# Transformer block with attention, clustered feed-forward layer and grouped state-space mixer

A Trainium2 kernel in raw Bass, and a series of changes to it. Each change is traced through the code, then its result is given.

The kernel runs a setup stage, attention, a feed-forward stage masked by clusters, a state-space mixer and the feed-forward stage again one after another over 1024 rows, with weights and activations split into a high and a low part for three-pass matmuls. The mixer goes through 8 groups of 16 heads, taken as 8 pairs: group 0 and group 7 are written out, and `Fori(1, MG - 1)` covers those between. The sync queue loads weights, gpsimd splits them and sums squares, and the tensor engine forms products in PSUM banks 0 and 1 and spreads running sums into banks 2 and 3. The scalar engine applies `tap0`, Silu and Exp, and the vector engine masks, mixes, convolves and gates. Small rings such as `decay[:, a]`, `w_raw` and `wo_hi` are reused, and counting semaphores whose targets are computed from the group and pair numbers order every access.

## The inputs

The reference program's inputs, by name, type and shape:

~~~text
L0_attn_a_x: float32 [4, 256, 512]
L0_attn_a_w_attn: float32 [1536, 512]
L0_attn_a_w_proj: float32 [512, 512]
L0_attn_a_adapter_wte: float32 [10, 512]
L0_attn_a_gating: float32 [1]
L0_attn_b_in_proj_w: float32 [18560, 512]
L0_attn_b_conv_w: float32 [10240, 1, 4]
L0_attn_b_conv_b: float32 [10240]
L0_attn_b_dt_bias: float32 [128]
L0_attn_b_A_log: float32 [128]
L0_attn_b_D: float32 [128]
L0_attn_b_norm_w: float32 [8192]
L0_attn_b_out_w: float32 [512, 8192]
L0_ffn_weight: float32 [512, 512]
L0_ffn_bias: float32 [512]
L0_ffn_centroids: float32 [64, 512]
L0_ffn_assignments: int32 [512]
~~~

## The kernel

This version passes the check below. Parts that the changes do not touch are left out, as marked.

~~~python
from contextlib import ExitStack
import numpy as np
import concourse.bass as bass
from concourse import mybir
F32 = mybir.dt.float32
F32R = mybir.dt.float32r
BF16 = mybir.dt.bfloat16
I32 = mybir.dt.int32
ALU = mybir.AluOpType
ACT = mybir.ActivationFunctionType
AX = mybir.AxisListType
P = 128
B, T, C = 4, 256, 512
ROWS = B * T
NT = ROWS // P
KT = C // P
EPS = 1e-5
MASKED = -1e30
HEADS, HD = 32, 16
SLOT = 32
HG = HEADS // 4
NPRE = 10
PG = 4
NCL = 64
THRESHOLD = 0.01
TEMPERATURE = 0.1
MH, MP, MN, MG, MK = 128, 64, 128, 8, 4
PAIRS = MH // 2 // MG
NXT = MH * MP // P
GHEADS = MH // MG
BLK = 3 * P
GS = MH * MP // MG
# ... lines 33 to 36 left out
def layernorm_stats(nc, dve, x, t, stats, mv, s, base):
    dve.bn_stats(stats[:, t, :], x[:, t, :]).then_inc(s["stat"], 1)
    dve.wait_ge(s["stat"], 2 * (base + t) + 1)
    dve.bn_aggr(mv[:, t, :], stats[:, t, :]).then_inc(s["stat"], 1)
def layernorm_rstd(pool, t, mv, mhalf, s, base):
    pool.wait_ge(s["stat"], 2 * (base + t + 1))
    pool.tensor_scalar(mv[:, t, 1:2], mv[:, t, 1:2], EPS, None, ALU.add).then_inc(s["veps"], 1)
    pool.wait_ge(s["veps"], base + t + 1)
    pool.tensor_tensor(mv[:, t, 1:2], mv[:, t, 1:2], mhalf[:, 0:1], ALU.pow).then_inc(s["rstd"], 1)
class Shared:
    pass
def build_layernorm(nc, sh, ctx, tag, bank0, full, into=None):
# ... lines 49 to 51 left out
    ln.stats = ctx.enter_context(nc.sbuf_tensor(tag + "_stats", [P, NT, 6], F32))
    ln.mv = ctx.enter_context(nc.sbuf_tensor(tag + "_mv", [P, NT, 2], F32))
    ln.xn = ctx.enter_context(nc.sbuf_tensor(tag + "_xn", [P, 2, C], F32))
    ln.hi, ln.lo = into or [ctx.enter_context(nc.sbuf_tensor(tag + name, [P, KT, n * P], F32R))
# ... lines 56 to 58 left out
    def stats_dve(dve, t):
        layernorm_stats(nc, dve, sh.x, t, ln.stats, ln.mv, ln.s, 0)
    def rstd_pool(pool, t):
        layernorm_rstd(pool, t, ln.mv, sh.mhalf, ln.s, 0)
# ... lines 63 to 95 left out
def setup(nc, sh, block, x_in):
    made, xin = sh.sem("setup_made"), sh.x_arrived
    @block.sync
    def _(sp):
        for t in range(NT):
            sp.dma_start(sh.x[:, t, :], x_in[t * P:(t + 1) * P, :]).then_inc(xin[t], 16)
    @block.gpsimd
    def _(pool):
        pool.memset(sh.mhalf[:, :], -0.5).then_inc(made, 1)
        pool.memset(sh.ident[:, :], 0.0).then_inc(made, 1)
        pool.memset(sh.zeros[:, :], 0.0).then_inc(made, 1)
        pool.wait_ge(made, 3)
        pool.affine_select(out=sh.ident[:, :], in_=sh.ident[:, :], compare_op=ALU.not_equal, fill=1.0,
                           base=0, pattern=[[-1, P]], channel_multiplier=1).then_inc(made, 1)
        pool.affine_select(out=sh.mask_qk[:, :], in_=sh.zeros[:, :], compare_op=ALU.is_ge, fill=MASKED,
                           base=0, pattern=[[-1, P]], channel_multiplier=1).then_inc(made, 1)
        pool.affine_select(out=sh.mask_kq[:, :], in_=sh.zeros[:, :], compare_op=ALU.is_ge, fill=MASKED,
                           base=0, pattern=[[1, P]], channel_multiplier=-1).then_inc(made, 1)
        pool.wait_ge(made, 4)
        pool.tensor_copy(sh.ident16[:, :], sh.ident[:, :]).then_inc(made, 1)
        pool.wait_ge(made, 7)
def build_attention(nc, sh, ins):
    with ExitStack() as ctx:
        def sb(name, shape, dt=F32):
            return ctx.enter_context(nc.sbuf_tensor("att_" + name, shape, dt))
# ... lines 121 to 130 left out
        def isb(name, shape, dt=F32):
            return inner.enter_context(nc.sbuf_tensor("att_" + name, shape, dt))
        with inner:
            ln = build_layernorm(nc, sh, inner, "ln1", 6, False)
            NRAW = 2
# ... lines 136 to 154 left out
            def _(sp):
                for n, (c, k) in enumerate(chunks):
                    at_least(sp, w_lo_done, n - NRAW + 1)
                    sp.dma_start(wq_raw[:, n % NRAW, :], ins["w_attn_T"][k * P:(k + 1) * P, c * C:(c + 1) * C])\
                      .then_inc(w_in[n % NRAW], 16)
                sp.wait_ge(made, 7)
                sp.wait_ge(ad_rows, 2)
                for s in range(8):
                    sp.dma_start(av_bd[s * NPRE:(s + 1) * NPRE, :, s, :],
                                 av_rows[:, s:HEADS:8, :]).then_inc(ad_v, 16)
                sp.wait_ge(ad_v, 8 * 16)
            @block.gpsimd
            def _(pool):
# ... lines 168 to 177 left out
                for n, (c, k) in enumerate(chunks):
                    if k == 0 and c < 2:
                        ln.rstd_pool(pool, c)
                    pool.wait_ge(w_hi_done, n + 1)
                    pool.tensor_tensor(wq_lo[:, c, k, :], wq_raw[:, n % NRAW, :], wq_hi[:, c, k, :].bitcast(F32),
                                       ALU.subtract).then_inc(w_lo_done, 1)
# ... lines 184 to 191 left out
            def _(act):
# ... lines 193 to 197 left out
                def split_hi(n):
                    c, k = chunks[n]
                    act.wait_ge(w_in[n % NRAW], 16 * (n // NRAW + 1))
                    act.copy(wq_hi[:, c, k, :], wq_raw[:, n % NRAW, :]).then_inc(w_hi_done, 1)
                def v_out(t):
                    act.wait_ge(proj, 3 * t + 3)
# ... lines 204 to 337 left out
        NI = B * HG
# ... lines 339 to 364 left out
        HALVES = 2
# ... lines 366 to 371 left out
        def _(sp):
            for k in range(KT):
                at_least(sp, wp_lo, k - 1)
                sp.dma_start(w_raw[:, k % 2, :], ins["w_proj_T"][k * P:(k + 1) * P, :]).then_inc(wp_in[k], 16)
        @block.gpsimd
        def _(pool):
            for k in range(KT):
                pool.wait_ge(wp_in[k], 16)
                pool.tensor_copy(w_hi[:, k, :], w_raw[:, k % 2, :]).then_inc(wp_hi, 1)
                pool.wait_ge(wp_hi, k + 1)
                pool.tensor_tensor(w_lo[:, k, :], w_raw[:, k % 2, :], w_hi[:, k, :].bitcast(F32), ALU.subtract)\
                    .then_inc(wp_lo, 1)
        @block.scalar
        def _(act):
            for n in range(4 * B):
                act.wait_ge(q_turned, n + 1)
                act.copy(qT[:, (n // 4) % 2, 4 * (n % 2):4 * (n % 2) + 4, (n % 4 // 2) * P:(n % 4 // 2 + 1) * P],
                         heads_of_bank(ps[:, 6 + n % 2, :])).then_inc(q_out, 1)
            for i in range(n_steps):
                if i < NI:
                    act.wait_ge(scored2, i + 1)
                    at_least(act, pv, i - 1)
                    act.activation(probs[:, i % 2, :, :], ps[:, 0:4, 0:BLK], ACT.Exp).then_inc(exped, 1)
                for stage, t in side.get(i, []):
                    if stage == "a_scores":
                        act.wait_ge(aux_free, first_use[(stage, t)] + 1)
                        act.activation(ea[:, t % 2, :, :], ea[:, t % 2, :, :], ACT.Exp,
                                       scale=4.0 / float(np.sqrt(np.float32(C)))).then_inc(a_exp, 1)
        @block.vector
        def _(dve):
# ... lines 402 to 410 left out
            def run(stage, t):
# ... lines 412 to 452 left out
                elif stage == "y_turn2":
                    src = bank(n).rearrange("p (k c) -> p k c", k=KT)
                    dve.tensor_copy(y_hi[:, t % 2, :, :], src).then_inc(y_hi_done, 1)
                    dve.wait_ge(y_hi_done, t + 1)
                    dve.tensor_tensor(y_lo[:, t % 2, :, :], src, y_hi[:, t % 2, :, :].bitcast(F32), ALU.subtract)\
# ... lines 458 to 470 left out
        def _(pe):
# ... lines 472 to 515 left out
            def values(i):
                b, hg = i // HG, i % HG
                pe.wait_ge(exped, i + 1)
                at_least(pe, pv_out, i - 1)
                for s in range(4):
# ... lines 521 to 578 left out
def build_ffn(nc, sh, ins, tag):
    with ExitStack() as ctx:
        def sb(name, shape, dt=F32):
            return ctx.enter_context(nc.sbuf_tensor(f"{tag}_{name}", shape, dt))
# ... lines 583 to 606 left out
        BANKS = [3, 4, 5, 0, 1]
        block = ctx.enter_context(nc.Block())
        @block.sync
        def _(sp):
            sp.wait_ge(made, 1)
            sp.dma_start(c_raw[:, :, 0:NCL], ins["centroids_T"]).then_inc(c_in, 16)
            sp.dma_start(w_raw[:, :, :], ins["w_ffn_T"].rearrange("(k p) n -> p k n", p=P)).then_inc(w_in, 16)
            sp.dma_start(assigned[:, :], ins["assignments"].partition_broadcast(NCL)).then_inc(misc, 16)
            sp.dma_start(bias[:, :], ins["ffn_bias"].partition_broadcast(P)).then_inc(misc, 16)
        @block.gpsimd
        def _(pool):
            pool.memset(c_raw[:, :, :], 0.0).then_inc(made, 1)
            pool.iota(cluster_id[:, :], pattern=[[0, 1]], base=0, channel_multiplier=1,
                      allow_small_or_imprecise_dtypes=True).then_inc(made, 1)
            for t in range(2):
                ln.rstd_pool(pool, t)
            pool.wait_ge(c_in, 16)
            pool.tensor_copy(c_hi[:, :, :], c_raw[:, :, :]).then_inc(c_done, 1)
            pool.wait_ge(c_done, 1)
            pool.tensor_tensor(c_lo[:, :, :], c_raw[:, :, :], c_hi[:, :, :].bitcast(F32), ALU.subtract)\
                .then_inc(c_done, 1)
            for t in range(2, NT):
                ln.rstd_pool(pool, t)
            for k in range(KT):
                pool.wait_ge(w_hi_done, k + 1)
                pool.tensor_tensor(w_lo[:, k, :], w_raw[:, k, :], w_hi[:, k, :].bitcast(F32), ALU.subtract)\
                    .then_inc(w_lo_done, 1)
        @block.scalar
        def _(act):
            for t in range(NT):
                ln.hi_act(act, t)
                if t >= NT - KT:
                    act.wait_ge(w_in, 16)
                    act.copy(w_hi[:, t - NT + KT, :], w_raw[:, t - NT + KT, :]).then_inc(w_hi_done, 1)
            for half in range(2):
                act.wait_ge(logits, half + 1)
                act.copy(logits_T[:, half * 512:(half + 1) * 512], ps[0:NCL, half, :]).then_inc(logits_out, 1)
            act.wait_ge(sm, 2)
            act.activation(prob[:, :, :], prob[:, :, :], ACT.Exp, scale=1.0 / TEMPERATURE).then_inc(ex, 1)
        @block.vector
        def _(dve):
# ... lines 648 to 677 left out
            dve.wait_ge(sm, 7)
            dve.tensor_scalar(row[:, 3, :], row[:, 0, :], THRESHOLD, None, ALU.is_gt).then_inc(sm, 1)
            dve.wait_ge(best_T, 1)
            dve.tensor_reduce(best_c[:, :], ps[0:NCL, 6, 0:P], AX.X, ALU.max).then_inc(sm, 1)
# ... lines 682 to 686 left out
            dve.wait_ge(masked, 1)
            dve.tensor_tensor(bias_m[:, :], mask[:, :], bias[:, :], ALU.mult).then_inc(masked, 1)
            dve.wait_ge(masked, 2)
            for t in range(NT):
# ... lines 691 to 700 left out
        def _(pe):
# ... lines 702 to 708 left out
            def dense_rows(t):
# ... lines 710 to 714 left out
                three_pass(pe, ps[:, BANKS[t % 5], :],
                           lambda k: (ln.hi[:, k, t * P:(t + 1) * P], ln.lo[:, k, t * P:(t + 1) * P]),
                           lambda k: (w_hi[:, k, :], w_lo[:, k, :])).then_inc(dense, 1)
            for t in range(NT):
                ln.turn_pe(pe, t)
# ... lines 720 to 729 left out
            pe.wait_ge(sm, 6)
            pe.transpose(ps[0:NCL, 6, 0:P], best[:, :], sh.ident[:, :]).then_inc(best_T, 1)
            dense_rows(3)
            pe.wait_ge(sm, 10)
            pe.wait_ge(hot, 2)
            pe.matmul(ps[:, 7, :], chosen[:, :], one_hot[:, :], start=True, stop=True).then_inc(mask_ps, 1)
            for t in range(4, NT):
                dense_rows(t)
LEAD = 5
NEXT = [(kind, k) for k in range(1, PAIRS + 1) for kind in "xg"] + [("b", 0), ("c", 0)]
CONVS = [it for it in NEXT if it[0] != "g"]
RAW = 3
FAR_BELOW = -1e38
WCOLS = len(CONVS) * (MK + 1) + PAIRS
AUX_GROUP = 4 + 2 * PAIRS + 2 * NT + 2
def stream_order():
    tile = {"g": lambda g, k: g * PAIRS + k, "x": lambda g, k: NXT + g * PAIRS + k,
            "b": lambda g, k: 2 * NXT + g, "c": lambda g, k: 2 * NXT + MG + g}
    order = [2 * NXT + 2 * MG, tile["b"](0, 0), tile["c"](0, 0), tile["x"](0, 0), tile["g"](0, 0)]
    for g in range(MG):
        for kind, k in NEXT:
            gg, kk = (g + 1, 0) if kind in "bc" or k == PAIRS else (g, k)
            if gg < MG:
                order.append(tile[kind](gg, kk))
    return order
def build_mixer(nc, sh, ins):
    with ExitStack() as ctx:
        def sb(name, shape, dt=F32):
            return ctx.enter_context(nc.sbuf_tensor("mix_" + name, shape, dt))
# ... lines 759 to 761 left out
        cum_parts = nc.dram_tensor("cum_parts", (3, MH, ROWS), BF16, kind="Internal").ap()
# ... lines 763 to 770 left out
        with ExitStack() as inner:
            def isb(name, shape, dt=F32):
                return inner.enter_context(nc.sbuf_tensor("mdt_" + name, shape, dt))
# ... lines 774 to 785 left out
            def _(sp):
                sp.dma_start(w_raw[:, :, :].rearrange("p k c -> p (k c)"), w_stream[0, :, :]).then_inc(w_in, 16)
                sp.dma_start(head[:, 0:1], ins["dt_bias"].unsqueeze(1)).then_inc(c_in, 16)
                sp.dma_start(head[:, 1:2], ins["A_log"].unsqueeze(1)).then_inc(c_in, 16)
                sp.dma_start(consts[:, :, :], ins["consts"]).then_inc(c_in, 16)
                sp.dma_start(lead_w[:, :], ins["lead_w"]).then_inc(c_in, 16)
                sp.dma_start(norm_w[:, :, :], ins["norm_w"]).then_inc(c_in, 16)
                sp.wait_ge(c_in, 5 * 16)
                for part in range(3):
                    sp.wait_ge(split, (1, 3, 5)[part])
                    sp.dma_start(cum_parts[part, :, :], parts[:, part, :]).then_inc(moved, 16)
                sp.wait_ge(moved, 3 * 16)
            @block.gpsimd
            def _(pool):
                pool.memset(sel[:, :, :], 0.0).then_inc(made, 1)
                pool.memset(ones[:, :], 1.0).then_inc(made, 1)
                pool.wait_ge(w_in, 16)
                pool.tensor_copy(w_hi[:, :, :], w_raw[:, :, :]).then_inc(w_done, 1)
                pool.wait_ge(w_done, 1)
                pool.tensor_tensor(w_lo[:, :, :], w_raw[:, :, :], w_hi[:, :, :].bitcast(F32), ALU.subtract)\
                    .then_inc(w_done, 1)
                for t in range(NT):
                    ln.rstd_pool(pool, t)
                for part in range(3):
                    pool.wait_ge(made, 2 + part)
                    pool.affine_select(out=sel[:, :, :], in_=sel[:, :, :], compare_op=ALU.not_equal, fill=1.0,
                                       base=-part * GHEADS, pattern=[[-1, GHEADS], [0, P]], channel_multiplier=1)\
                        .then_inc(made, 1)
            @block.scalar
            def _(act):
                for t in range(NT):
                    ln.hi_act(act, t)
                act.wait_ge(c_in, 5 * 16)
                act.activation(head[:, 2:3], head[:, 1:2], ACT.Exp).then_inc(ex, 1)
                act.wait_ge(step, 3)
                act.activation(e[:, :], e[:, :], ACT.Exp).then_inc(ex, 1)
            @block.vector
            def _(dve):
# ... lines 824 to 877 left out
            def _(pe):
                for t in range(NT):
                    ln.turn_pe(pe, t)
                pe.wait_ge(w_done, 2)
                for half in range(2):
                    pe.wait_ge(ln.s["lo"], 4 * half + 4)
                    cols = slice(half * 512, (half + 1) * 512)
                    three_pass(pe, ps[:, half, :], lambda k: (w_hi[:, k, :], w_lo[:, k, :]),
                               lambda k: (xnT_hi[:, k, cols], xnT_lo[:, k, cols])).then_inc(proj, 1)
                STEPS = 22
                for n in range(4):
                    pe.wait_ge(step, STEPS)
                    src = (dt, cum)[n // 2]
                    for j in range(4):
                        t = 4 * (n % 2) + j
                        last = pe.transpose(ps[:, 2 + n, j * P:(j + 1) * P], src[:, t * P:(t + 1) * P],
                                            sh.ident[:, :])
                    last.then_inc(turned, 1)
# ... lines 896 to 910 left out
        square = sb("square", [P, ROWS])
        squares = sb("squares", [P, ROWS])
        ones1 = sb("ones1", [P, 1])
        rstd = sb("rstd", [P, NT])
        u = sb("u", [P, NT, C])
        w_arrived, wo_arrived = [sem(f"w_arrived{r}") for r in range(RAW)], [sem(f"wo_arrived{r}") for r in range(2)]
        w_hi_done, w_lo_done = sem("w_hi_done"), sem("w_lo_done")
        wo_scaled, wo_hi_done, wo_lo_done = sem("wo_scaled"), sem("wo_hi_done"), sem("wo_lo_done")
        cum_arrived = sem("cum_arrived")
        ones_made, cur_ready, cur_norm_ready = sem("ones_made"), sem("cur_ready"), sem("cur_norm_ready")
        projected, tapped, convolved = sem("projected"), sem("tapped"), sem("convolved")
        silu_x, silu_g = sem("silu_conv"), sem("silu_gate")
        spread, exped, selected, mixed, y_done = (sem("spread"), sem("exped"), sem("selected"), sem("mixed"),
                                                  sem("y_done"))
        aux, aux_free, x_dt_ready = sem("aux"), sem("aux_free"), sem("x_dt_ready")
        y_skip, y_gated, g_hi_done, g_lo_done = sem("y_skip"), sem("y_gated"), sem("g_hi_done"), sem("g_lo_done")
        squared, summed = sem("squared"), sem("squares_summed")
        rstd_done = sem("rstd_done")
        block = ctx.enter_context(nc.Block())
        def n_product(g, item):
            return LEAD + len(NEXT) * g + NEXT.index(item)
        def n_conv(g, item):
            return LEAD - 2 + len(CONVS) * g + CONVS.index(item)
        def n_gate(g, k):
            return 1 + PAIRS * g + k - 1
# ... lines 936 to 938 left out
        LEAD_AUX = 2
        MISSING = NT + 2
        def n_aux(g, at):
            lacks = 2 if isinstance(g, int) and g == MG else 0
            return LEAD_AUX - MISSING - lacks + AUX_GROUP * g + at
# ... lines 944 to 946 left out
        def bursts_before(g, k):
            return n_aux(g, AUX_B2 + NT) if k < 4 else n_aux(g, AUX_B1 + NT)
        def aux_bank(at):
            return ps[:, 6 + at % 2, :]
        def over_groups(engine, body):
            body(0, True, False)
            with engine.Fori(1, MG - 1) as g:
                body(g, False, False)
            body(MG - 1, False, True)
        def blocks(ap):
            return ap.rearrange("p (a c) -> p a c", c=P)
        def ahead(last):
            n = len(items(last))
            return [(0, j) for j in range(2, n)] + ([] if last else [(1, 0), (1, 1)])
        @block.sync
        def _(sp):
            def load_w(n, at):
                at_least(sp, w_lo_done, n - RAW)
                sp.dma_start(w_raw[:, at % RAW, :], w_stream[bass.ds(n, 1), :, :]).then_inc(w_arrived[at % RAW], 16)
            def load_wo(g, k):
                at_least(sp, wo_lo_done, PAIRS * g + k - 1)
                sp.dma_start(wo_raw[:, k % 2, :], wo_stream[bass.ds(PAIRS * g + k, 1), :, :])\
                    .then_inc(wo_arrived[k % 2], 16)
            def body(g, first, last):
                at_least(sp, spread, GHEADS * g)
                for part in range(3):
                    sp.dma_start(cum[part * GHEADS:(part + 1) * GHEADS, :],
                                 cum_parts[part, bass.ds(GHEADS * g, GHEADS), :]).then_inc(cum_arrived, 16)
                w = ahead(last)
                for k in range(PAIRS):
                    for dg, j in w[2 * k:2 * k + 2]:
                        load_w(LEAD + len(NEXT) * (g + dg) + j, LEAD + j)
                    load_wo(g, k)
                for dg, j in w[2 * PAIRS:]:
                    load_w(LEAD + len(NEXT) * (g + dg) + j, LEAD + j)
            for n in range(1, LEAD + 2):
                load_w(n, n)
            over_groups(sp, body)
        @block.gpsimd
        def _(pool):
            def split_w(n, at, uses):
                if not (isinstance(n, int) and n < 3):
                    pool.wait_ge(projected, 2 * (n - 2))
                pool.wait_ge(w_arrived[at % RAW], 16 * uses)
                raw = w_raw[:, at % RAW, :].rearrange("p (k c) -> p k c", c=P)
                one = ones1[:, 0:1].unsqueeze(2).broadcast_to([P, KT, P])
                pool.tensor_tensor(w_hi[:, at % 2, :, :], raw, one, ALU.mult).then_inc(w_hi_done, 1)
                pool.wait_ge(w_hi_done, n)
                pool.tensor_tensor(w_lo[:, at % 2, :, :], raw, w_hi[:, at % 2, :, :].bitcast(F32),
                                   ALU.subtract).then_inc(w_lo_done, 1)
            def raw_uses(at):
                return at // RAW + (1 if at % RAW else 0)
            def split_ahead(g, dg, j):
                split_w(LEAD + len(NEXT) * (g + dg) + j, LEAD + j, len(NEXT) // RAW * (g + dg) + raw_uses(LEAD + j))
            def split_wo(g, k, first):
                if not (first and k < 4):
                    pool.wait_ge(aux, bursts_before(g, k))
                if k == 0:
                    pool.wait_ge(cur_norm_ready, g + 1)
                pool.wait_ge(wo_arrived[k % 2], 16 * (PAIRS // 2 * g + k // 2 + 1))
                n = PAIRS * g + k + 1
                raw = wo_raw[:, k % 2, :]
                pool.tensor_tensor(raw, raw, cur_norm[:, k:k + 1].broadcast_to([P, C]), ALU.mult).then_inc(wo_scaled, 1)
                pool.wait_ge(wo_scaled, n)
                pool.tensor_tensor(wo_hi[:, k % 4, :], raw, ones1[:, 0:1].broadcast_to([P, C]), ALU.mult)\
                    .then_inc(wo_hi_done, 1)
                pool.wait_ge(wo_hi_done, n)
                pool.tensor_tensor(wo_lo[:, k % 4, :], raw, wo_hi[:, k % 4, :].bitcast(F32),
                                   ALU.subtract).then_inc(wo_lo_done, 1)
            def add_squares(g, k, first):
                if k == 0 and not first:
                    pool.wait_ge(aux, n_aux(g, AUX_CB))
                pool.wait_ge(y_gated, PAIRS * g + k + 1)
                gk = gated[:, k % 2, :]
                if k == 0:
                    pool.tensor_tensor(squares[:, :], gk, gk, ALU.mult).then_inc(summed, 1)
                else:
                    pool.tensor_tensor(square[:, :], gk, gk, ALU.mult).then_inc(squared, 1)
                    pool.wait_ge(summed, PAIRS * g + k)
                    pool.wait_ge(squared, (PAIRS - 1) * g + k)
                    pool.tensor_tensor(squares[:, :], squares[:, :], square[:, :], ALU.add).then_inc(summed, 1)
            def group_rstd(g):
                pool.wait_ge(aux_free, n_aux(g + 1, AUX_CB))
                pool.tensor_tensor(rstd[:, :], rstd[:, :], sh.mhalf[:, 0:1].broadcast_to([P, NT]), ALU.pow)\
                    .then_inc(rstd_done, 1)
            def body(g, first, last):
                pool.tensor_copy(cur_norm[:, :], norm_w[:, bass.ds(g, 1), :].rearrange("p a k -> p (a k)"))\
                    .then_inc(cur_norm_ready, 1)
                if not first:
                    group_rstd(g - 1)
                w = ahead(last)
                for k in range(PAIRS):
                    for a in range(2):
                        for dg, j in w[2 * k + a:2 * k + a + 1]:
                            split_ahead(g, dg, j)
                    split_wo(g, k, first)
                    add_squares(g, k, first)
                for dg, j in w[2 * PAIRS:]:
                    split_ahead(g, dg, j)
            pool.memset(ones1[:, :], 1.0).then_inc(ones_made, 1)
            pool.wait_ge(ones_made, 1)
            for n in range(1, LEAD + 2):
                split_w(n, n, raw_uses(n))
            over_groups(pool, body)
            group_rstd(MG - 1)
        @block.scalar
        def _(act):
            def tap0(n_prod, dst, w, bias):
                for half in range(2):
                    act.wait_ge(projected, 2 * (n_prod - 1) + half + 1)
                    act.activation(dst[:, half * 512:(half + 1) * 512], ps[:, half, :], ACT.Identity,
                                   scale=w, bias=bias).then_inc(tapped, 1)
            def silu_conv(n_cv, dst):
                act.wait_ge(convolved, 6 * (n_cv + 1))
                act.activation(dst, dst, ACT.Silu).then_inc(silu_x, 1)
            def silu_gate(n_prod, dst):
                for half in range(2):
                    act.wait_ge(projected, 2 * (n_prod - 1) + half + 1)
                    act.activation(dst[:, half * 512:(half + 1) * 512], ps[:, half, :], ACT.Silu).then_inc(silu_g, 1)
            def cur_conv(item):
                c = CONVS.index(item)
                return cur[:, c * MK + MK - 1:c * MK + MK], cur[:, len(CONVS) * MK + c:len(CONVS) * MK + c + 1]
            def exps(g, k, a, first):
                head = GHEADS * g + 2 * k + a
                hc = 2 * k + a
                if not (first and hc < 2):
                    act.wait_ge(y_done, head - 1)
                act.wait_ge(selected, head + 1)
                for b in range(B):
                    act.activation(decay[:, a, b, 2 * P:BLK], ps[:, 2 + b // 2, (b % 2) * T + P:(b % 2 + 1) * T],
                                   ACT.Exp, bias=cur_ncum[:, 2 * b, hc:hc + 1])
                for b in range(B):
                    for i in range(2):
                        diag = decay[:, a, b, i * P:(i + 1) * P]
                        last = act.activation(diag, diag, ACT.Exp, bias=cur_ncum[:, 2 * b + i, hc:hc + 1])
                last.then_inc(exped, 1)
            def body(g, first, last):
                act.wait_ge(cur_ready, g + 1)
                for k in range(PAIRS):
                    has_next = not (last and k == PAIRS - 1)
                    buf = (k + 1) % 2
                    exps(g, k, 0, first)
                    if has_next:
                        if not (first and k == 0):
                            act.wait_ge(y_gated, PAIRS * g + k)
                        w, bias = cur_conv(("x", k + 1))
                        tap0(n_product(g, ("x", k + 1)), xT[:, buf, :], w, bias)
                    exps(g, k, 1, first)
                    if has_next:
                        silu_conv(n_conv(g, ("x", k + 1)), xT[:, buf, :])
                        if not (first and k == 0):
                            act.wait_ge(g_lo_done, PAIRS * g + k)
                            act.wait_ge(summed, PAIRS * g + k)
                        silu_gate(n_product(g, ("g", k + 1)), gated[:, buf, :])
                if not last:
                    for kind, dst in (("b", bT), ("c", cT)):
                        w, bias = cur_conv((kind, 0))
                        tap0(n_product(g, (kind, 0)), dst, w, bias)
                    for kind, dst in (("b", bT), ("c", cT)):
                        silu_conv(n_conv(g, (kind, 0)), dst[:, :])
# ... lines 1107 to 1114 left out
        def _(dve):
            def conv_taps(n_cv, dst, w):
                for half in range(2):
                    dve.wait_ge(tapped, 2 * n_cv + half + 1)
                    d = dst[:, half * 512:(half + 1) * 512].rearrange("p (b t) -> p b t", t=T)
                    src = ps[:, half, :].rearrange("p (b t) -> p b t", t=T)
                    for shift in range(1, MK):
                        done = 6 * n_cv + 3 * half + shift
                        if shift > 1:
                            dve.wait_ge(convolved, done - 1)
                        dve.scalar_tensor_tensor(out=d[:, :, shift:T], in0=src[:, :, 0:T - shift],
                                                 scalar=w[:, MK - 1 - shift:MK - shift], in1=d[:, :, shift:T],
                                                 op0=ALU.mult, op1=ALU.add).then_inc(convolved, 1)
            def scale_x(n_use, at, first_head):
                for half in range(2):
                    dve.wait_ge(aux, n_use + half + 1)
                    dtb = dt_rows[:, 4 * half:4 * half + 4, bass.ds(first_head, 2)]
                    dve.tensor_tensor(x_dt[:, 4 * half:4 * half + 4, :].rearrange("p t (h c) -> p t h c", c=MP),
                                      aux_bank(at + half).rearrange("p (t h c) -> p t h c", t=4, c=MP),
                                      dtb.unsqueeze(3).broadcast_to([P, 4, 2, MP]), ALU.mult).then_inc(aux_free, 1)
            def cur_w(item):
                c = CONVS.index(item)
                return cur[:, c * MK:(c + 1) * MK]
            def causal(g, k, a, first):
                head = GHEADS * g + 2 * k + a
                dve.wait_ge(spread, head + 1)
                if not (first and k == 0):
                    dve.wait_ge(y_done, head - 1)
                for half in range(2):
                    last = dve.tensor_tensor(decay[:, a, 2 * half:2 * half + 2, 0:T].rearrange("p b (i c) -> p b i c", c=P),
                                             ps[:, 2 + half, :].rearrange("p (b i c) -> p b i c", i=2, c=P),
                                             sh.mask_kq[:, :].unsqueeze(1).unsqueeze(1).broadcast_to([P, 2, 2, P]),
                                             ALU.min)
                last.then_inc(selected, 1)
            def mix(g, k, a):
                head = GHEADS * g + 2 * k + a
                dve.wait_ge(exped, head + 1)
                dve.tensor_tensor(decay[:, a, :, :], decay[:, a, :, :], cb[:, :, :], ALU.mult).then_inc(mixed, 1)
            def second_burst(g):
                for t in range(NT):
                    dve.wait_ge(aux, n_aux(g + 1, AUX_B2 + t) + 1)
                    dve.tensor_tensor(u[:, t, :], u[:, t, :], aux_bank(AUX_B2 + t), ALU.add).then_inc(aux_free, 1)
            def variance(g):
                for half in range(2):
                    dve.wait_ge(aux, n_aux(g + 1, AUX_VAR + half) + 1)
                    dve.tensor_scalar(rstd[:, 4 * half:4 * half + 4], aux_bank(AUX_VAR + half)[:, 0:4],
                                      1.0 / GS, EPS, ALU.mult, ALU.add).then_inc(aux_free, 1)
            def add_to_x(g):
                dve.wait_ge(rstd_done, g + 1)
                for t in range(NT):
                    dve.scalar_tensor_tensor(out=x[:, t, :], in0=u[:, t, :], scalar=rstd[:, t:t + 1],
                                             in1=x[:, t, :], op0=ALU.mult, op1=ALU.add)
            def body(g, first, last):
                if not first:
                    dve.wait_ge(exped, GHEADS * g)
                    dve.wait_ge(convolved, 6 * n_conv(g, CONVS[0]))
                dve.tensor_copy(cur[:, :], consts[:, bass.ds(g, 1), :].rearrange("p a c -> p (a c)"))
                dve.tensor_copy(cur_ncum[:, :, :], ncum_rows[:, :, bass.ds(GHEADS * g, GHEADS)]).then_inc(cur_ready, 1)
                if not first:
                    second_burst(g - 1)
                    variance(g - 1)
                for b in range(B):
                    dve.wait_ge(aux, n_aux(g, AUX_CB + b) + 1)
                    dve.tensor_copy(cb[:, b, :], aux_bank(AUX_CB + b)[:, 0:BLK]).then_inc(aux_free, 1)
                dve.wait_ge(cur_ready, g + 1)
                dve.wait_ge(aux_free, n_aux(g, AUX_CB + B))
                if not first:
                    add_to_x(g - 1)
                for k in range(PAIRS):
                    has_next = not (last and k == PAIRS - 1)
                    pair = PAIRS * g + k
                    causal(g, k, 0, first)
                    mix(g, k, 0)
                    if has_next:
                        conv_taps(n_conv(g, ("x", k + 1)), xT[:, (k + 1) % 2, :], cur_w(("x", k + 1)))
                    causal(g, k, 1, first)
                    mix(g, k, 1)
                    if k == 4:
                        for t in range(NT):
                            dve.wait_ge(aux, n_aux(g, AUX_B1 + t) + 1)
                            dve.tensor_copy(u[:, t, :], aux_bank(AUX_B1 + t)).then_inc(aux_free, 1)
                    dve.wait_ge(y_done, GHEADS * g + 2 * k + 2)
                    for half in range(2):
                        cols = slice(half * 512, (half + 1) * 512)
                        d_col = len(CONVS) * (MK + 1) + k
                        dve.scalar_tensor_tensor(out=xT[:, k % 2, cols], in0=xT[:, k % 2, cols],
                                                 scalar=cur[:, d_col:d_col + 1], in1=ps[:, 4 + half, :],
                                                 op0=ALU.mult, op1=ALU.add).then_inc(y_skip, 1)
                    dve.wait_ge(silu_g, 2 * pair + 2)
                    dve.wait_ge(y_skip, 2 * pair + 2)
                    dve.tensor_tensor(gated[:, k % 2, :], xT[:, k % 2, :], gated[:, k % 2, :], ALU.mult)\
                        .then_inc(y_gated, 1)
                    if k % 4 == 0 and not (first and k < 4):
                        dve.wait_ge(aux, bursts_before(g, k))
                    dve.wait_ge(y_gated, pair + 1)
                    dve.tensor_copy(g_hi[:, k % 4, :], gated[:, k % 2, :]).then_inc(g_hi_done, 1)
                    dve.wait_ge(g_hi_done, pair + 1)
                    dve.tensor_tensor(g_lo[:, k % 4, :], gated[:, k % 2, :], g_hi[:, k % 4, :].bitcast(F32),
                                      ALU.subtract).then_inc(g_lo_done, 1)
                    if has_next:
                        scale_x(n_aux(g, aux_pair(k)), aux_pair(k), GHEADS * g + 2 * k + 2)
                if not last:
                    for kind, dst in (("b", bT), ("c", cT)):
                        conv_taps(n_conv(g, (kind, 0)), dst, cur_w((kind, 0)))
# ... lines 1219 to 1226 left out
        def _(pe):
            before = [(None, 0)]
            def product(n, at):
                pe.wait_ge(w_lo_done, n)
                for half in range(2):
                    kind, count = before[0]
                    if kind == "conv":
                        pe.wait_ge(convolved, 6 * count + 3 * half + 3)
                    elif kind == "gate":
                        pe.wait_ge(silu_g, 2 * count + half + 1)
# ... lines 1237 to 1242 left out
            def spread_cum(g, k, a, first):
# ... lines 1244 to 1247 left out
                for half in range(2):
                    last = pe.matmul(ps[:, 2 + half, :], sel[:, 2 * k + a, :],
                                     cum[:, half * 512:(half + 1) * 512], start=True, stop=True)
                last.then_inc(spread, 1)
            def turn_x(n_use, at, conv, buf):
                pe.wait_ge(silu_x, conv + 1)
                for half in range(2):
# ... lines 1255 to 1259 left out
                    last.then_inc(aux, 1)
            def out_burst(n_use, at, half_groups):
                pe.wait_ge(g_lo_done, 4 * half_groups)
                pe.wait_ge(wo_lo_done, 4 * half_groups)
                for t in range(NT):
                    at_least(pe, aux_free, n_use + t - 1)
                    cols = slice(t * P, (t + 1) * P)
                    last = three_pass(pe, aux_bank(at + t), lambda s: (g_hi[:, s, cols], g_lo[:, s, cols]),
                                      lambda s: (wo_hi[:, s, :], wo_lo[:, s, :])).then_inc(aux, 1)
            def sum_squares(g):
                pe.wait_ge(summed, PAIRS * (g + 1))
# ... lines 1271 to 1277 left out
            def y_of_pair(g, k, first):
                pair = PAIRS * g + k
                at_least(pe, y_skip, 2 * pair)
                for a in range(2):
                    pe.wait_ge(mixed, GHEADS * g + 2 * k + a + 1)
                    if a == 0:
                        pe.wait_ge(aux_free, x_ready(g, k, first))
                    for b in range(B):
# ... lines 1286 to 1289 left out
                        last = pe.matmul(out[:, P:T], x_dt[:, 2 * b + 1, 64 * a:64 * a + 64], m[:, 1, :],
                                         start=False, stop=True)
                    last.then_inc(y_done, 1)
            def x_ready(g, k, first):
                if k == 0:
                    return LEAD_AUX if first else n_aux(g - 1, aux_pair(PAIRS - 1) + 2)
                return n_aux(g, aux_pair(k - 1) + 2)
            def body(g, first, last):
                if not first:
                    before[0] = ("conv", n_conv(g - 1, CONVS[-1]))
                    out_burst(n_aux(g, AUX_B2), AUX_B2, 2 * g)
                    sum_squares(g - 1)
                pe.wait_ge(silu_x, n_conv(g, CONVS[0]))
                for b in range(B):
                    at_least(pe, aux_free, n_aux(g, AUX_CB + b) - 1)
                    out = aux_bank(AUX_CB + b)
                    t0 = b * T
                    pe.matmul(blocks(out[:, 0:BLK])[:, 0::2, :], bT[:, t0:t0 + P],
                              blocks(cT[:, t0:t0 + T]), start=True, stop=False, skip_group_check=True)
                    pe.matmul(out[:, P:2 * P], bT[:, t0 + P:t0 + T], cT[:, t0 + P:t0 + T], start=False, stop=True,
                              skip_group_check=True).then_inc(aux, 1)
                for k in range(PAIRS):
                    has_next = not (last and k == PAIRS - 1)
                    spread_cum(g, k, 0, first)
                    if has_next:
                        next_product(g, ("x", k + 1))
                    spread_cum(g, k, 1, first)
                    if has_next:
                        next_product(g, ("g", k + 1))
                    if k == 4:
                        out_burst(n_aux(g, AUX_B1), AUX_B1, 2 * g + 1)
                    y_of_pair(g, k, first)
                    if has_next:
                        turn_x(n_aux(g, aux_pair(k)), aux_pair(k), n_conv(g, ("x", k + 1)), (k + 1) % 2)
                if not last:
                    next_product(g, ("b", 0))
                    next_product(g, ("c", 0))
# ... lines 1327 to 1333 left out
def build(nc, ins, out):
    with ExitStack() as ctx:
# ... lines 1336 to 1338 left out
        def sem(name):
            sh.held.append(nc.alloc_semaphore(name=name))
            return sh.held[-1]
        sh.sem = sem
        sb = lambda name, shape, dt=F32: ctx.enter_context(nc.sbuf_tensor(name, shape, dt))
        sh.ps = ctx.enter_context(nc.psum_tensor("ps", [P, 8, 512], F32))
# ... lines 1345 to 1360 left out
            def _(sp):
                for t in range(NT):
                    sp.dma_start(out[t * P:(t + 1) * P, :], sh.x[:, t, :]).then_inc(stored, 16)
                sp.wait_ge(stored, 16 * NT)
# ... lines 1365 to 1394 left out
def kernel(**inputs):
# ... lines 1396 to 1414 left out
    for name, v in arrays.items():
        v = np.ascontiguousarray(v)
        given["in_" + name] = v
        ins[name] = nc.dram_tensor("in_" + name, v.shape, mybir.dt.from_np(v.dtype), kind="ExternalInput").ap()
    out = nc.dram_tensor("out_rows", (ROWS, C), F32, kind="ExternalOutput").ap()
# ... lines 1420 to 1423 left out
~~~

## The check

Each version is built for the chip and then run in the instruction-level simulator with its race detector on. The run must end, and the outputs must be finite and agree with the reference within bounds. A version can fail by a data race (a PSUM bank conflict among them), a semaphore race, a deadlock, NaN or inf, wrong values, a read of memory that it has not written, or a refusal by the build. The simulator fills memory that was never written with NaN and refuses most reads of bytes that still belong to an earlier tile.

## Change 1, to the kernel above

~~~diff
--- before.py
+++ after.py
@@ -1005,13 +1005,12 @@
                     pool.wait_ge(cur_norm_ready, g + 1)
                 pool.wait_ge(wo_arrived[k % 2], 16 * (PAIRS // 2 * g + k // 2 + 1))
                 n = PAIRS * g + k + 1
-                raw = wo_raw[:, k % 2, :]
-                pool.tensor_tensor(raw, raw, cur_norm[:, k:k + 1].broadcast_to([P, C]), ALU.mult).then_inc(wo_scaled, 1)
+                pool.tensor_scalar(wo_raw[:, k % 2, :], wo_raw[:, k % 2, :], cur_norm[:, k:k + 1], None,
+                                   ALU.mult).then_inc(wo_scaled, 1)
                 pool.wait_ge(wo_scaled, n)
-                pool.tensor_tensor(wo_hi[:, k % 4, :], raw, ones1[:, 0:1].broadcast_to([P, C]), ALU.mult)\
-                    .then_inc(wo_hi_done, 1)
+                pool.tensor_copy(wo_hi[:, k % 4, :], wo_raw[:, k % 2, :]).then_inc(wo_hi_done, 1)
                 pool.wait_ge(wo_hi_done, n)
-                pool.tensor_tensor(wo_lo[:, k % 4, :], raw, wo_hi[:, k % 4, :].bitcast(F32),
+                pool.tensor_tensor(wo_lo[:, k % 4, :], wo_raw[:, k % 2, :], wo_hi[:, k % 4, :].bitcast(F32),
                                    ALU.subtract).then_inc(wo_lo_done, 1)
             def add_squares(g, k, first):
                 if k == 0 and not first:
~~~

In `split_wo`, the scaling of `wo_raw` becomes a `tensor_scalar` with `cur_norm` as a per-partition operand, and the product with `ones1` that filled `wo_hi` becomes a `tensor_copy`. Two things are to be checked: whether `wo_hi` and `wo_lo` still hold a correct split of the scaled row, and whether `wo_scaled` and `wo_hi_done` still order each gpsimd write before its next reader.

In `split_wo` the old scaling multiplied `wo_raw` by `cur_norm[:, k:k + 1].broadcast_to([P, C])`, one value per partition repeated over 512 columns. `tensor_scalar` with `ALU.mult` takes the same `[P, 1]` operand and forms the same products in place. The old fill of `wo_hi` multiplied by `ones1`, which holds 1.0; `tensor_copy` hands the same values to the same destination. `wo_lo` is the scaled row minus `wo_hi` read with `.bitcast(F32)`, so any rounding in `wo_hi` returns in the remainder and the split holds.

The count is `n = PAIRS * g + k + 1`, from 1 for the first call to 64 for the last, and each write adds 1 to its own semaphore. `pool.wait_ge(wo_scaled, n)` stands between the scaling and the copy that reads it. `pool.wait_ge(wo_hi_done, n)` stands between the copy and the subtraction. The Trainium skill (GPSIMD Engine Reference) says that consecutive Pool instructions are no barrier between its cores; these two waits give the order, and neither moved.

Verdict: it passes the check.

Result: the version passed the check.

## Change 2, on top of change 1

~~~diff
--- before.py
+++ after.py
@@ -920,6 +920,7 @@
         ones_made, cur_ready, cur_norm_ready = sem("ones_made"), sem("cur_ready"), sem("cur_norm_ready")
         projected, tapped, convolved = sem("projected"), sem("tapped"), sem("convolved")
         silu_x, silu_g = sem("silu_conv"), sem("silu_gate")
+        copied = sem("copied")
         spread, exped, selected, mixed, y_done = (sem("spread"), sem("exped"), sem("selected"), sem("mixed"),
                                                   sem("y_done"))
         aux, aux_free, x_dt_ready = sem("aux"), sem("aux_free"), sem("x_dt_ready")
@@ -984,13 +985,15 @@
             over_groups(sp, body)
         @block.gpsimd
         def _(pool):
+            def apart():
+                pool.wait_ge(ones_made, 1)
             def split_w(n, at, uses):
                 if not (isinstance(n, int) and n < 3):
                     pool.wait_ge(projected, 2 * (n - 2))
                 pool.wait_ge(w_arrived[at % RAW], 16 * uses)
+                apart()
                 raw = w_raw[:, at % RAW, :].rearrange("p (k c) -> p k c", c=P)
-                one = ones1[:, 0:1].unsqueeze(2).broadcast_to([P, KT, P])
-                pool.tensor_tensor(w_hi[:, at % 2, :, :], raw, one, ALU.mult).then_inc(w_hi_done, 1)
+                pool.tensor_copy(w_hi[:, at % 2, :, :], raw).then_inc(w_hi_done, 1)
                 pool.wait_ge(w_hi_done, n)
                 pool.tensor_tensor(w_lo[:, at % 2, :, :], raw, w_hi[:, at % 2, :, :].bitcast(F32),
                                    ALU.subtract).then_inc(w_lo_done, 1)
@@ -998,6 +1001,12 @@
                 return at // RAW + (1 if at % RAW else 0)
             def split_ahead(g, dg, j):
                 split_w(LEAD + len(NEXT) * (g + dg) + j, LEAD + j, len(NEXT) // RAW * (g + dg) + raw_uses(LEAD + j))
+            def select_causal(g, hc):
+                pool.wait_ge(copied, GHEADS * g + hc + 1)
+                apart()
+                view = decay[:, hc % 2, :, 0:2 * P].rearrange("p b (a c) -> p b a c", c=P)
+                pool.affine_select(out=view, in_=view, compare_op=ALU.is_ge, fill=FAR_BELOW, base=0,
+                                   pattern=[[0, B], [0, 2], [1, P]], channel_multiplier=-1).then_inc(selected, 1)
             def split_wo(g, k, first):
                 if not (first and k < 4):
                     pool.wait_ge(aux, bursts_before(g, k))
@@ -1036,6 +1045,7 @@
                 w = ahead(last)
                 for k in range(PAIRS):
                     for a in range(2):
+                        select_causal(g, 2 * k + a)
                         for dg, j in w[2 * k + a:2 * k + a + 1]:
                             split_ahead(g, dg, j)
                     split_wo(g, k, first)
@@ -1070,10 +1080,13 @@
                 hc = 2 * k + a
                 if not (first and hc < 2):
                     act.wait_ge(y_done, head - 1)
-                act.wait_ge(selected, head + 1)
+                act.wait_ge(spread, head + 1)
+                act.activation(decay[:, a, :, 0:T].rearrange("p (h b) c -> p h b c", b=2),
+                               ps[:, 2:4, :].rearrange("p h (b c) -> p h b c", c=T), ACT.Identity).then_inc(copied, 1)
                 for b in range(B):
                     act.activation(decay[:, a, b, 2 * P:BLK], ps[:, 2 + b // 2, (b % 2) * T + P:(b % 2 + 1) * T],
                                    ACT.Exp, bias=cur_ncum[:, 2 * b, hc:hc + 1])
+                act.wait_ge(selected, head + 1)
                 for b in range(B):
                     for i in range(2):
                         diag = decay[:, a, b, i * P:(i + 1) * P]
@@ -1134,17 +1147,6 @@
             def cur_w(item):
                 c = CONVS.index(item)
                 return cur[:, c * MK:(c + 1) * MK]
-            def causal(g, k, a, first):
-                head = GHEADS * g + 2 * k + a
-                dve.wait_ge(spread, head + 1)
-                if not (first and k == 0):
-                    dve.wait_ge(y_done, head - 1)
-                for half in range(2):
-                    last = dve.tensor_tensor(decay[:, a, 2 * half:2 * half + 2, 0:T].rearrange("p b (i c) -> p b i c", c=P),
-                                             ps[:, 2 + half, :].rearrange("p (b i c) -> p b i c", i=2, c=P),
-                                             sh.mask_kq[:, :].unsqueeze(1).unsqueeze(1).broadcast_to([P, 2, 2, P]),
-                                             ALU.min)
-                last.then_inc(selected, 1)
             def mix(g, k, a):
                 head = GHEADS * g + 2 * k + a
                 dve.wait_ge(exped, head + 1)
@@ -1182,11 +1184,9 @@
                 for k in range(PAIRS):
                     has_next = not (last and k == PAIRS - 1)
                     pair = PAIRS * g + k
-                    causal(g, k, 0, first)
                     mix(g, k, 0)
                     if has_next:
                         conv_taps(n_conv(g, ("x", k + 1)), xT[:, (k + 1) % 2, :], cur_w(("x", k + 1)))
-                    causal(g, k, 1, first)
                     mix(g, k, 1)
                     if k == 4:
                         for t in range(NT):
~~~

Causal masking moves from the vector engine to gpsimd: `exps` copies PSUM into `decay`, `select_causal` fills with `FAR_BELOW`, and `split_w` fills `w_hi` by `tensor_copy`. Two things are to be checked: whether `copied` and `selected` order every access to `decay` across the engines, and whether gpsimd can reach each `select_causal` without a cycle of waits through `split_ahead`, `split_wo` and `add_squares`.

Slot `decay[:, a]` returns every second head. `exps` waits for `y_done` at `head - 1`, so the matmuls of `head - 2` have read it. The Identity fills columns 0 to 255 and adds 1 to `copied`. `select_causal` waits for `copied` at `head + 1`, rewrites those columns and adds 1 to `selected`. The off-diagonal Exps write only columns 256 to 383, the diagonal Exps follow `act.wait_ge(selected, head + 1)`, `mix` waits on `exped`, and `y_of_pair` on `mixed`. Every access is ordered.

Pair `k` of group 0 starts with `6 + 2 * k` splits made, and its products are numbers `5 + 2 * k` and `6 + 2 * k`. The `split_ahead` between the selects waits for the first; the preceding `silu_gate` needed `summed` at only `k - 1`, long given. `add_squares` waits for this pair's `y_gated`, which needs no select beyond this pair's two, both issued. From `k = 4`, `split_wo` waits for a burst that the vector engine empties after mixing heads 8 and 9, and both their selects precede that `split_wo`. In later groups `split_wo` below `k = 4` waits for the `AUX_B2` burst and `group_rstd` for `aux_free`; the tensor and vector engines serve both before their pair loops, without a select of that group. No wait closes a circle.

Verdict: it passes the check.

Result: the version passed the check.

## Change 3, on top of change 2

~~~diff
--- before.py
+++ after.py
@@ -1013,10 +1013,12 @@
                 if k == 0:
                     pool.wait_ge(cur_norm_ready, g + 1)
                 pool.wait_ge(wo_arrived[k % 2], 16 * (PAIRS // 2 * g + k // 2 + 1))
+                apart()
                 n = PAIRS * g + k + 1
                 pool.tensor_scalar(wo_raw[:, k % 2, :], wo_raw[:, k % 2, :], cur_norm[:, k:k + 1], None,
                                    ALU.mult).then_inc(wo_scaled, 1)
                 pool.wait_ge(wo_scaled, n)
+                apart()
                 pool.tensor_copy(wo_hi[:, k % 4, :], wo_raw[:, k % 2, :]).then_inc(wo_hi_done, 1)
                 pool.wait_ge(wo_hi_done, n)
                 pool.tensor_tensor(wo_lo[:, k % 4, :], wo_raw[:, k % 2, :], wo_hi[:, k % 4, :].bitcast(F32),
@@ -1168,7 +1170,7 @@
             def body(g, first, last):
                 if not first:
                     dve.wait_ge(exped, GHEADS * g)
-                    dve.wait_ge(convolved, 6 * n_conv(g, CONVS[0]))
+                    dve.wait_ge(tapped, 2 * n_conv(g, CONVS[0]))
                 dve.tensor_copy(cur[:, :], consts[:, bass.ds(g, 1), :].rearrange("p a c -> p (a c)"))
                 dve.tensor_copy(cur_ncum[:, :, :], ncum_rows[:, :, bass.ds(GHEADS * g, GHEADS)]).then_inc(cur_ready, 1)
                 if not first:
~~~

The change adds two `apart()` waits to `split_wo` and makes the vector `body` wait on `tapped` instead of `convolved` before it overwrites `cur`. Two things are to be checked: whether `tapped` at `2 * n_conv(g, CONVS[0])` covers every scalar-engine read of the old `cur`, and whether the last reads of `cur` in `conv_taps` are ordered before the overwrite.

Each half of a `tap0` adds 1 to `tapped`, and in `body` it reads its weight and bias from `cur`. At `g = 1`, `n_conv(g, CONVS[0])` is 3 + 10 = 13, so the wait asks for 26: both halves of convolutions 0 to 12, the last being `("c", 0)` of group 0. The next `tap0` stands behind `act.wait_ge(cur_ready, g + 1)`, which needs the overwrite first. Every scalar-engine read is covered.

`conv_taps` for convolution 12 reads `cur` on the vector engine, and it waits for `tapped` at 26 itself before its second half. The new wait is therefore already met and orders nothing there. The last tap (half 1, shift 3) starts once `convolved` is 77, reads `cur[:, 36:37]` and raises the count to 78. `body(1)` waits for `exped` and `tapped`, both raised by the scalar engine, and then issues `dve.tensor_copy(cur[:, :], ...)` over that column. The Trainium skill (VectorE: DVE Perf Modes) calls the drain between operations no data-visibility fence. The write races with the read; the `apart()` waits sit on gpsimd.

Verdict: it fails with a data race.

Result: the version failed with a data race.

~~~text
RaceCondition: Single-core race (core 0)
WRITE(mix_cur) without proper synchronization with prior op READ(mix_cur) which is DVE instruction #691, but this WRITE is only synchronized with DVE instructions through #690.
Prior Instruction I-7425 : DVE TensorScalarPtr wait:S[mix_convolved]>=77 out=[dt.float32@mix_cT_set+515:[[1024, 128], [256, 2], [1, 253]]] in=[dt.float32@ps_set+512:[[4096, 128], [256, 2], [1, 253]], dt.float32@mix_cur_set+36:[[58, 128], [1, 1]], dt.float32@mix_cT_set+515:[[1024, 128], [256, 2], [1, 253]]] op0=AluOpType.mult reverse0=False op1=AluOpType.add reverse1=False apply_transpose=False is_tensor_scalar_addr=False is_scalar_tensor_tensor=True is_tensor_tensor_scan=False negate_second_output=False  update:S[mix_convolved]++1
[cut]
~~~

## Change 4, on top of change 2

~~~diff
--- before.py
+++ after.py
@@ -991,9 +991,9 @@
                 if not (isinstance(n, int) and n < 3):
                     pool.wait_ge(projected, 2 * (n - 2))
                 pool.wait_ge(w_arrived[at % RAW], 16 * uses)
-                apart()
                 raw = w_raw[:, at % RAW, :].rearrange("p (k c) -> p k c", c=P)
-                pool.tensor_copy(w_hi[:, at % 2, :, :], raw).then_inc(w_hi_done, 1)
+                one = ones1[:, 0:1].unsqueeze(2).broadcast_to([P, KT, P])
+                pool.tensor_tensor(w_hi[:, at % 2, :, :], raw, one, ALU.mult).then_inc(w_hi_done, 1)
                 pool.wait_ge(w_hi_done, n)
                 pool.tensor_tensor(w_lo[:, at % 2, :, :], raw, w_hi[:, at % 2, :, :].bitcast(F32),
                                    ALU.subtract).then_inc(w_lo_done, 1)
@@ -1013,10 +1013,12 @@
                 if k == 0:
                     pool.wait_ge(cur_norm_ready, g + 1)
                 pool.wait_ge(wo_arrived[k % 2], 16 * (PAIRS // 2 * g + k // 2 + 1))
+                apart()
                 n = PAIRS * g + k + 1
                 pool.tensor_scalar(wo_raw[:, k % 2, :], wo_raw[:, k % 2, :], cur_norm[:, k:k + 1], None,
                                    ALU.mult).then_inc(wo_scaled, 1)
                 pool.wait_ge(wo_scaled, n)
+                apart()
                 pool.tensor_copy(wo_hi[:, k % 4, :], wo_raw[:, k % 2, :]).then_inc(wo_hi_done, 1)
                 pool.wait_ge(wo_hi_done, n)
                 pool.tensor_tensor(wo_lo[:, k % 4, :], wo_raw[:, k % 2, :], wo_hi[:, k % 4, :].bitcast(F32),
~~~

The change makes `split_w` fill `w_hi` by a product with a broadcast of `ones1` instead of `apart()` and a `tensor_copy`, and adds two `apart()` calls to `split_wo`. Two things are to be checked: whether the memset of `ones1` is complete before `split_w` first reads it, and whether `w_hi` and `w_lo` still form a correct split of `w_raw`.

`pool.memset(ones1[:, :], 1.0).then_inc(ones_made, 1)` is followed on the same queue by `pool.wait_ge(ones_made, 1)`. Only then come `split_w(n, n, raw_uses(n))` for `n` from 1 to 6 and `over_groups(pool, body)`. Every read of `ones1` in `split_w` therefore stands behind a completed memset, with or without an `apart()` inside it. The two calls in `split_wo` wait for the same 1, which the queue has already seen.

`raw` views one `w_raw` slot as `[P, 4, 128]`, and `one` is broadcast to that shape. A product with 1.0 hands `w_hi` the value that the copy handed it. `w_lo` is `raw` minus `w_hi` read with `.bitcast(F32)`, so any rounding in `w_hi` returns there. `pool.wait_ge(w_hi_done, n)` separates the product from the subtraction. Slot `at % 2` of `w_hi` last held product `n - 2`, and `pool.wait_ge(projected, 2 * (n - 2))` waits for both of its halves. The split is correct and ordered.

Verdict: it passes the check.

Result: the version passed the check.

## Change 5, on top of change 2

~~~diff
--- before.py
+++ after.py
@@ -1013,10 +1013,12 @@
                 if k == 0:
                     pool.wait_ge(cur_norm_ready, g + 1)
                 pool.wait_ge(wo_arrived[k % 2], 16 * (PAIRS // 2 * g + k // 2 + 1))
+                apart()
                 n = PAIRS * g + k + 1
                 pool.tensor_scalar(wo_raw[:, k % 2, :], wo_raw[:, k % 2, :], cur_norm[:, k:k + 1], None,
                                    ALU.mult).then_inc(wo_scaled, 1)
                 pool.wait_ge(wo_scaled, n)
+                apart()
                 pool.tensor_copy(wo_hi[:, k % 4, :], wo_raw[:, k % 2, :]).then_inc(wo_hi_done, 1)
                 pool.wait_ge(wo_hi_done, n)
                 pool.tensor_tensor(wo_lo[:, k % 4, :], wo_raw[:, k % 2, :], wo_hi[:, k % 4, :].bitcast(F32),
@@ -1086,7 +1088,6 @@
                 for b in range(B):
                     act.activation(decay[:, a, b, 2 * P:BLK], ps[:, 2 + b // 2, (b % 2) * T + P:(b % 2 + 1) * T],
                                    ACT.Exp, bias=cur_ncum[:, 2 * b, hc:hc + 1])
-                act.wait_ge(selected, head + 1)
                 for b in range(B):
                     for i in range(2):
                         diag = decay[:, a, b, i * P:(i + 1) * P]
~~~

The change adds two `apart()` waits to `split_wo` and removes the scalar engine's wait on `selected` before the diagonal exponentials in `exps`. Two things are to be checked: whether each diagonal `ACT.Exp` reads `decay` only after `select_causal` has written it, and whether `exped`, on which `mix` waits, implies that both engines have finished with that head's `decay`.

For head 0 the scalar engine issues the Identity that writes `decay[:, 0, :, 0:T]` and adds 1 to `copied`. Four Exps on columns 256 to 383 follow, and then the first diagonal Exp, which reads `decay[:, 0, 0, 0:P]`. No scalar-engine line waits for `copied`. The removed wait had tied the two together, since `selected` rises only after gpsimd has seen `copied`. The diagonal Exp now reads columns whose write by the Identity is not known to be complete, a race on one queue whatever gpsimd does.

That Exp is also unordered against `select_causal`, which rewrites the Identity's 256 columns once `copied` is 1; a select that comes late would put `FAR_BELOW` over finished exponentials. `exped` rises after the eighth diagonal Exp with no part played by gpsimd, so `mix`, which waits only for `exped` at `head + 1`, may run while the select still writes. The `apart()` waits test `ones_made` and order nothing on `decay`.

Verdict: it fails with a data race.

Result: the version failed with a data race.

~~~text
RaceCondition: Single-core race (core 0)
READ(mix_decay) without proper synchronization with prior op WRITE(mix_decay) which is Activation instruction #147, but this READ is only synchronized with Activation instructions through #144.
Prior Instruction I-5755 : ACT Activation wait:S[mix_spread]>=1 out=[dt.float32@mix_decay_set:[[3072, 128], [384, 4], [1, 256]]] in=[dt.float32@ps_set+1024:[[4096, 128], [1, 1024]], 0, 1, 0] func=ActivationFunctionType.Identity  update:S[mix_copied]++1
Current Instruction I-5760 : ACT Activation out=[dt.float32@mix_decay_set:[[3072, 128], [1, 128]]] in=[dt.float32@mix_decay_set:[[3072, 128], [1, 128]], dt.float32@mix_cur_ncum_set:[[128, 128], [1, 1]], 1, 0] func=ActivationFunctionType.Exp 
~~~
